# A change to a kernel

A Trainium2 kernel in raw Bass. Each change is traced through the code before it is run; then its result is given, and at the end why.

## The inputs

From the reference program:

~~~python
kernel_name = 'mk_decoder_preln_d1_seqx_r4_f9f6ab'
~~~

The reference program's inputs, by name, type and shape:

~~~text
x: float32 [8, 256, 256]
ctx_1024: float32 [8, 256, 256]
L0_attn_Wq: float32 [256, 256]
L0_attn_bq: float32 [256]
L0_attn_Wk: float32 [256, 256]
L0_attn_bk: float32 [256]
L0_attn_Wv: float32 [256, 256]
L0_attn_bv: float32 [256]
L0_attn_Wo: float32 [256, 256]
L0_attn_bo: float32 [256]
L0_xattn_Wq: float32 [256, 256]
L0_xattn_Wk: float32 [256, 256]
L0_xattn_Wv: float32 [256, 256]
L0_xattn_Wfc: float32 [256, 256]
L0_ffn_gamma: float32 [256]
L0_ffn_beta: float32 [256]
L0_ffn_Wg: float32 [8, 256]
L0_ffn_W1: float32 [8, 256, 1024]
L0_ffn_b1: float32 [8, 1024]
L0_ffn_W2: float32 [8, 1024, 256]
L0_ffn_b2: float32 [8, 256]
~~~

## The kernel

This version passes the check below. Parts that the changes do not touch are left out, as marked.

~~~python
import concourse.bass as bass
from concourse import mybir
from contextlib import ExitStack
NTOK = 2048
D = 256
F = 1024
E = 8
NI = 16
G = 256
NT = 23
NA = 2 * NT
NROW = NTOK + 128
CONSTS = {}
_at = 0
for _name, _n in (("ident", 128), ("lower", 128), ("ones", 128), ("block", 128), ("head", 8),
                  ("iotas", 128), ("iotaa", NA), ("tri", 64), ("thr", 8), ("tok1", 16),
                  ("iotae", 8), ("iotag", NT), ("m01", 2), ("spare", 1)):
    CONSTS[_name] = (_at, _at + _n)
    _at += _n
NCONST = _at
class Queue:
    def __init__(self, sem):
        self.sem = sem
        self.count = 0
        self.items = []
    def __call__(self, fn, *waits):
        self.count += 1
        self.items.append((fn, waits, (self.sem, 1)))
        return (self.sem, self.count)
    def dma(self, fn, slot, *waits):
        slot[1] += 16
        self.items.append((fn, waits, (slot[0], 16)))
        return (slot[0], slot[1])
    def wait(self, *waits):
        self.items.append((None, waits, None))
    def run(self, eng):
        met = []
        for fn, waits, inc in self.items:
            for sem, value in waits:
                if not any(s is sem and v >= value for s, v in met):
                    eng.wait_ge(sem, value)
                    met = [(s, v) for s, v in met if s is not sem] + [(sem, value)]
            if fn is not None:
                fn(eng).then_inc(*inc)
class Bank:
    def __init__(self, ap):
        self.ap = ap
        self.read = ()
def decoder_layer(nc, x, ctx_in, ctxT, aw, ab, awo, abo, xw, xwqT, xfc, ff, b1, b2, gb, wg, consts, out):
# ... lines 50 to 54 left out
    ALU = mybir.AluOpType
    ACT = mybir.ActivationFunctionType
    X = mybir.AxisListType.X
    P = 128
    with ExitStack() as top:
        phase = ExitStack()
        top.enter_context(phase)
        def sem(name):
            return top.enter_context(nc.semaphore(name))
        def sb(name, shape, dt=fp32, where=top):
            return where.enter_context(nc.sbuf_tensor(name, shape, dt))
        pe, act, dve, pool, sp = (Queue(sem(n)) for n in ("s_pe", "s_act", "s_dve", "s_pool", "s_sp"))
        def slot(name):
            return [sem(name), 0]
        banks = [Bank(top.enter_context(nc.psum_tensor(f"bank{i}", [P, 512], fp32))) for i in range(8)]
        logits = banks[7]
        turn = [0]
        def bank():
            b = banks[turn[0] % 7]
            turn[0] += 1
            return b
        xn_d = nc.dram_tensor("xn_rows", [NTOK, D], fp32, kind="Internal").ap()
        cs = sb("cs", [P, NCONST])
        eps = sb("eps", [P, 4])
# ... lines 79 to 86 left out
        def const(name):
            a, b = CONSTS[name]
            return cs[:, a:b]
        ident = const("ident")
        def pa(name, shape, dt=fp32):
            return sb(name, shape, dt, phase)
        xin = pa("xin", [P, NI, D])
        cin = [pa(f"cin{k}", [P, 2, D]) for k in range(3)]
        cT = [pa(f"cT{k}", [P, 2, 256]) for k in range(3)]
# ... lines 96 to 114 left out
        tq = pa("tq", [P, 512])
        tk = pa("tk", [P, 2, D])
        phq = [pa(f"phq{k}", [P, 2, 256]) for k in range(2)]
        phk = [pa(f"phk{k}", [P, 2, D]) for k in range(2)]
        va = [pa(f"va{k}", [P, 2, 2, 132]) for k in range(2)]
        kvb = [pa(f"kvb{k}", [P, 2, 136]) for k in range(2)]
        rn = pa("rn", [P, 2, 16])
# ... lines 122 to 128 left out
        x2T_l = [pa(f"x2T_l{k}", [P, 2, 256], f32r) for k in range(2)]
        cT_h = [pa(f"cT_h{k}", [P, 2, 256], f32r) for k in range(2)]
        cT_l = [pa(f"cT_l{k}", [P, 2, 256], f32r) for k in range(2)]
        junk = pa("junk", [P, D])
        vsb = [pa(f"vsb{k}", [P, 2, D]) for k in range(2)]
# ... lines 134 to 144 left out
        mv = [[pa(f"mv{k}{n}", [P, 2, 2]) for k in range(2)] for n in range(3)]
        rs = [[pa(f"rs{k}{n}", [P, 8]) for k in range(2)] for n in range(5)]
        T = {}
        dc = [slot(f"d_c{k}") for k in range(3)]
        dct = [slot(f"d_ct{k}") for k in range(3)]
        def load_ctx(b):
            k = b % 3
            T["c", b] = sp.dma(lambda e: e.dma_start(cin[k][:, :, :],
                                                     ctx_in[b * 256:(b + 1) * 256, :].rearrange("(i p) d -> p i d", p=P)),
                               dc[k], *T.get(("cin_free", k), ()))
            T["ct", b] = sp.dma(lambda e: e.dma_start(cT[k][:, :, :],
                                                      ctxT[:, b * 256:(b + 1) * 256].rearrange("(j p) n -> p j n", p=P)),
                                dct[k], *T.get(("cTb_free", k), ()))
        def load_w(q, dst, src, name):
            return q.dma(lambda e: e.dma_start(dst[:, :, :], src.rearrange("(j p) n -> p j n", p=P)), slot(name))
        t_x = []
        for q in range(4):
            def load_x(e, q=q):
                return e.dma_start(xin[:, 4 * q:4 * q + 4, :],
                                   x[q * 512:(q + 1) * 512, :].rearrange("(i p) d -> p i d", p=P))
            t_x.append(sp.dma(load_x, slot(f"d_x{q}")))
            if q == 0:
                t_cs = sp.dma(lambda e: e.dma_start(cs[:, :], consts), slot("d_cs"))
                t_aw = load_w(act, aw_f, aw, "d_aw")
                t_ab = act.dma(lambda e: e.dma_start(ab_f[:, :], ab.partition_broadcast(2)), slot("d_ab"))
                load_ctx(0)
                t_xw = load_w(act, xw_f, xw, "d_xw")
                t_fc = load_w(sp, xfc_f, xfc, "d_fc")
                t_xq = load_w(sp, xqT_f, xwqT, "d_xq")
                t_wo = load_w(sp, awo_f, awo, "d_wo")
                load_ctx(1)
            if q == 1:
                t_gb = sp.dma(lambda e: e.dma_start(xnT_sb[:, :, :], gb), slot("d_gb"))
                t_wg = load_w(sp, wg_f, wg, "d_wg")
                load_ctx(2)
        t_z = pool(lambda e: e.memset(zero[:, :], 0.0))
        t_ep = pool(lambda e: e.memset(eps[:, 0:1], -0.5))
        t_on = pool(lambda e: e.memset(one_f[:, :], 1.0))
        t_va = [pool(lambda e, k=k: e.memset(va[k][:, :, :, 128:129], 1.0)) for k in range(2)]
        pool(lambda e: e.memset(eps[:, 1:2], -1.0))
        t_m1 = pool(lambda e: e.memset(eps[:, 2:3], 1.0))
        t_sp = act.dma(lambda e: e.dma_start(out[NTOK:NROW, :], zero[:, :]), slot("d_sp"), t_z)
        one = dve(lambda e: e.tensor_copy(one_r[:, :], one_f[:, :]), t_on)
        def split(q_h, q_l, h, l, src, *w):
            th = q_h(lambda e: e.tensor_copy(h, src), *w)
            tl = q_l(lambda e: e.tensor_tensor(l, src, h.bitcast(fp32), ALU.subtract), th)
            return th, tl
        def norm1(b):
            k = b % 2
            for i in range(2):
                dve(lambda e, i=i: e.bn_stats(st[0][k][:, i, :], xin[:, 2 * b + i, :]), t_x[b // 2])
            for i in range(2):
                t = dve(lambda e, i=i: e.bn_aggr(mv[0][k][:, i, :], st[0][k][:, i, :]), (dve.sem, dve.count - 1))
            t = pool(lambda e: e.tensor_scalar(rs[0][k][:, 0:2], mv[0][k][:, :, 1], 1e-5, None, ALU.add), t)
            t = pool(lambda e: e.tensor_tensor(rs[0][k][:, 2:4], rs[0][k][:, 0:2],
                                               eps[:, 0:1].to_broadcast([P, 2]), ALU.pow), t, t_ep)
            for i in range(2):
                t2 = dve(lambda e, i=i: e.tensor_scalar(xln[k][:, i, :], xin[:, 2 * b + i, :], mv[0][k][:, i, 0:1],
                                                        rs[0][k][:, 2 + i:3 + i], ALU.subtract, ALU.mult),
                         t, *T.get(("xln_free", k), ()))
            T["xln", b] = t2
        norm1(0)
        t_awh, t_awl = split(dve, dve, aw_h[:, :, :], aw_l[:, :, :], aw_f[:, :, :], t_aw)
        t = dve(lambda e: e.tensor_scalar(ab_f[:, 0:512], ab_f[:, 0:512], 1.0, None, ALU.add), t_ab)
        t = dve(lambda e: e.tensor_copy(ab_h[:, :], ab_f[:, :]), t)
        t = dve(lambda e: e.tensor_tensor(ab_f[:, :], ab_f[:, :], ab_h[:, :].bitcast(fp32), ALU.subtract), t)
        t_b = dve(lambda e: e.tensor_scalar(ab_t[:, :], ab_h[:, :].bitcast(fp32), const("m01")[0:2, 0:1], None, ALU.mult), t, t_cs)
        t_bias = dve(lambda e: e.scalar_tensor_tensor(ab_r[:, :], ab_f[:, :], const("m01")[0:2, 1:2], ab_t[:, :],
                                                      ALU.mult, ALU.add), t_b)
        def transposes(src, dst, ready, b):
            def go(e):
                for j in range(2):
                    for i in range(2):
                        last = e.transpose(dst.ap[:, j * 256 + i * 128:j * 256 + i * 128 + 128],
                                           src[:, i, j * 128:(j + 1) * 128], ident)
                return last
            return pe(go, ready, t_cs, *dst.read)
        def ctx_split(b):
            k = b % 2
            th, tl = split(pool, pool, cT_h[k][:, :, :], cT_l[k][:, :, :], cT[b % 3][:, :, :], T["ct", b],
                           *T.get(("cT_free", k), ()))
            T["cTb_free", b % 3] = (tl,)
            T["cT", b] = (th, tl)
        ctx_split(0)
        t_xkh, t_xkl = split(dve, dve, xk_h[:, :, :], xk_l[:, :, :], xw_f[:, :, D:3 * D], t_xw)
        T["qm"] = []
        for k in range(2):
            T["qm"] += split(pool, pool, qm_h[k][:, :, 0:D], qm_l[k][:, :, 0:D], xw_f[:, :, 0:D], t_xw)
        def three(e, o, ah, al, bh, bl, terms, first, last):
            n = 3 * terms
            m = 0
            for t in range(terms):
                for a_, b_ in ((ah, bh), (ah, bl), (al, bh)):
                    r = e.matmul(o, a_(t), b_(t), start=first and m == 0, stop=last and m == n - 1)
                    m += 1
            return r
        def s0(b):
            k = b % 2
            bk = bank()
            t = transposes(xln[k], bk, T["xln", b], b)
            T["xln_free", k] = (t,)
            def post():
                th = act(lambda e: e.activation(xT_h[k][:, :, :], bk.ap[:, :], ACT.Copy), t, *T.get(("xT_free", k), ()))
                tl = dve(lambda e: e.tensor_tensor(xT_l[k][:, :, :], bk.ap[:, :].rearrange("p (j n) -> p j n", j=2),
                                                   xT_h[k][:, :, :].bitcast(fp32), ALU.subtract), th)
                bk.read = (th, tl)
                T["xT", b] = (th, tl)
            return post
        def s1(b):
            k = b % 2
            bq = bank()
            bkv = [bank(), bank()]
            def goq(e):
                for m in range(2):
                    o = bq.ap[:, m * 256:(m + 1) * 256]
                    c = slice(m * 128, (m + 1) * 128)
                    e.matmul(o, ab_r[:, c], one_r[:, :], start=True, stop=False)
                    last = three(e, o, lambda t: aw_h[:, t, c], lambda t: aw_l[:, t, c],
                                 lambda t: xT_h[k][:, t, :], lambda t: xT_l[k][:, t, :], 2, False, True)
                return last
            tq_ = pe(goq, t_awl, t_bias, one, *T["xT", b], *bq.read)
            tkv = []
            for i in range(2):
                def gokv(e, i=i):
                    o = bkv[i].ap[:, :]
                    c = slice(i * 128, (i + 1) * 128)
                    e.matmul(o, one_r[:, 0:128], ab_r[:, 256:768], start=True, stop=False)
                    return three(e, o, lambda t: xT_h[k][:, t, c], lambda t: xT_l[k][:, t, c],
                                 lambda t: aw_h[:, t, 256:768], lambda t: aw_l[:, t, 256:768], 2, False, True)
                tkv.append(pe(gokv, *bkv[i].read))
            T["xT_free", k] = (tkv[1],)
            def post():
                tm = dve(lambda e: e.tensor_scalar(tq[:, :], bq.ap[:, :], 1.0, None, ALU.min), tq_, *T.get("tq_free", ()))
                ta = act(lambda e: e.activation(tq[:, :], tq[:, :], ACT.Exp, bias=eps[:, 1:2]), tm, t_m1)
                td = dve(lambda e: e.tensor_tensor(phq[k][:, :, :].rearrange("p a n -> p (a n)"), tq[:, :], bq.ap[:, :], ALU.max),
                         ta, *T.get(("phq_free", k), ()))
                bq.read = (ta, td)
                T["tq_free"] = (td,)
                T["phq", b] = td
                tks = []
                for i in range(2):
                    ta = act(lambda e, i=i: e.activation(tk[:, i, :], bkv[i].ap[:, 0:D], ACT.Relu, bias=eps[:, 2:3], scale=-1.0),
                             tkv[i], *T.get("tk_free", ()))
                    ta = act(lambda e, i=i: e.activation(tk[:, i, :], tk[:, i, :], ACT.Exp, scale=-1.0), ta)
                    tv = act(lambda e, i=i: e.activation(va[k][:, i, :, 0:128],
                                                         bkv[i].ap[:, D:2 * D].rearrange("p (m n) -> p m n", m=2), ACT.Copy),
                             *T.get(("va_free", k), ()))
                    td = dve(lambda e, i=i: e.tensor_tensor(phk[k][:, i, :], tk[:, i, :], bkv[i].ap[:, 0:D], ALU.max), tv, *T.get(("phk_free", k), ()))
                    bkv[i].read = (tv, td)
                    tks += [tv, td]
                T["tk_free"] = (td,)
                T["phk", b] = tks
            return post
        def s2(b):
            k = b % 2
            bk = bank()
            def go(e):
                for m in range(2):
                    for i in range(2):
                        last = e.matmul(bk.ap[:, m * 132:m * 132 + 129], phk[k][:, i, m * 128:(m + 1) * 128],
                                        va[k][:, i, m, 0:129], start=i == 0, stop=i == 1)
                return last
            t = pe(go, *T["phk", b], *t_va, *bk.read)
            T["phk_free", k] = T["va_free", k] = (t,)
            def post():
                fr = T.get(("kvb_free", k), ())
                ts = []
                for m in range(2):
                    ts.append(dve(lambda e, m=m: e.tensor_tensor(kvb[k][:, m, 0:128], bk.ap[:, m * 132:m * 132 + 128],
                                                                 const("block"), ALU.mult), t, t_cs, *fr))
                    ts.append(dve(lambda e, m=m: e.tensor_scalar(kvb[k][:, m, 128:136], const("head"),
                                                                 bk.ap[:, m * 132 + 128:m * 132 + 129], None, ALU.mult)))
                bk.read = (ts[-1],)
                T["kvb", b] = ts[-1]
            return post
        def s3(b):
            k = b % 2
            bn = [bank(), bank()]
            tn = []
            for i in range(2):
                def go(e, i=i):
                    for m in range(2):
                        last = e.matmul(bn[i].ap[:, m * 136:(m + 1) * 136], phq[k][:, m, i * 128:(i + 1) * 128],
                                        kvb[k][:, m, :], start=True, stop=True)
                    return last
                tn.append(pe(go, T["phq", b], T["kvb", b], *bn[i].read))
            T["phq_free", k] = T["kvb_free", k] = (tn[1],)
            def post():
                for i in range(2):
                    v = bn[i].ap[:, 0:272].rearrange("p (m n) -> p m n", m=2)
                    t = dve(lambda e, i=i, v=v: e.tensor_scalar(rn[:, i, :].rearrange("p (m h) -> p m h", m=2), v[:, :, 128:136],
                                                           1e-6, None, ALU.add), tn[i])
                    t = dve(lambda e, i=i: e.reciprocal(rn2[:, i, :], rn[:, i, :]), t)
                    for m in range(2):
                        t2 = dve(lambda e, i=i, m=m, v=v: e.tensor_tensor(
                            at_s[k][:, i, m * 128:(m + 1) * 128].rearrange("p (h c) -> p h c", h=8),
                            v[:, m, 0:128].rearrange("p (h c) -> p h c", h=8),
                            rn2[:, i, m * 8:(m + 1) * 8].unsqueeze(2).to_broadcast([P, 8, 16]), ALU.mult),
                            t, *T.get(("at_free", k), ()))
                    bn[i].read = (t2,)
                T["at", b] = t2
            return post
        def s4(b):
            k = b % 2
            bk = bank()
            t = transposes(at_s[k], bk, T["at", b], b)
            T["at_free", k] = (t,)
            def post():
                ta = act(lambda e: e.activation(aT[k][:, :, :], bk.ap[:, :], ACT.Copy), t, *T.get(("aT_free", k), ()))
                bk.read = (ta,)
                T["aT", b] = ta
            return post
        def s5(b):
            k = b % 2
            bk = bank()
            def go(e):
                for i in range(2):
                    o = bk.ap[:, i * 256:(i + 1) * 256]
                    e.matmul(o, one_r[:, 0:128], ab_r[:, 768:1024], start=True, stop=False)
                    for j in range(2):
                        last = e.matmul(o, aT[k][:, j, i * 128:(i + 1) * 128], awo_f[:, j, :], start=False, stop=j == 1)
                return last
            t = pe(go, T["aT", b], t_wo, *bk.read)
            T["aT_free", k] = (t,)
            def post():
                td = dve(lambda e: e.tensor_tensor(x1[k][:, :, :], xin[:, 2 * b:2 * b + 2, :],
                                                   bk.ap[:, :].rearrange("p (i n) -> p i n", i=2), ALU.add),
                         t, *T.get(("x1_free", k), ()))
                bk.read = (td,)
                for i in range(2):
                    dve(lambda e, i=i: e.bn_stats(st[1][k][:, i, :], x1[k][:, i, :]), td)
                for i in range(2):
                    ts = dve(lambda e, i=i: e.bn_aggr(mv[1][k][:, i, :], st[1][k][:, i, :]), (dve.sem, dve.count - 1))
                ts = pool(lambda e: e.tensor_scalar(rs[1][k][:, 0:2], mv[1][k][:, :, 1], 1e-5, None, ALU.add), ts)
                ts = pool(lambda e: e.tensor_tensor(rs[1][k][:, 2:4], rs[1][k][:, 0:2],
                                                    eps[:, 0:1].to_broadcast([P, 2]), ALU.pow), ts)
                for i in range(2):
                    t2 = dve(lambda e, i=i: e.tensor_scalar(x2l[k][:, i, :], x1[k][:, i, :], mv[1][k][:, i, 0:1],
                                                            rs[1][k][:, 2 + i:3 + i], ALU.subtract, ALU.mult),
                             ts, *T.get(("x2l_free", k), ()))
                T["x2l", b] = t2
                tp = pool(lambda e: e.tensor_tensor(xc[k][:, :, :], x1[k][:, :, :], cin[b % 3][:, :, :], ALU.add),
                          td, T["c", b], *T.get(("xc_free", k), ()))
                T["xc", b] = tp
                T["cin_free", b % 3] = (tp,)
                T["x1_free", k] = (t2, tp)
            return post
        def s6(b):
            k = b % 2
            bk = bank()
            t = transposes(x2l[k], bk, T["x2l", b], b)
            T["x2l_free", k] = (t,)
            def post():
                th = act(lambda e: e.activation(x2T_h[k][:, :, :], bk.ap[:, :], ACT.Copy), t, *T.get(("x2T_free", k), ()))
                tl = dve(lambda e: e.tensor_tensor(x2T_l[k][:, :, :], bk.ap[:, :].rearrange("p (j n) -> p j n", j=2),
                                                   x2T_h[k][:, :, :].bitcast(fp32), ALU.subtract), th)
                bk.read = (th, tl)
                T["x2T", b] = (th, tl)
            return post
        def c1(b):
            k = b % 2
            bs = [bank(), bank()]
            tc = []
            for i in range(2):
                def go(e, i=i):
                    c = slice(i * 128, (i + 1) * 128)
                    return three(e, bs[i].ap[:, :], lambda t: cT_h[k][:, t, c], lambda t: cT_l[k][:, t, c],
                                 lambda t: xk_h[:, t, :], lambda t: xk_l[:, t, :], 2, True, True)
                tc.append(pe(go, *T["cT", b], t_xkl, *bs[i].read))
            T["cT_free", k] = (tc[1],)
            def post():
                r = rs[2][k]
                tv = []
                for i in range(2):
                    ta = act(lambda e, i=i: e.activation(junk[:, :], bs[i].ap[:, 0:D], ACT.Square, accum_out=r[:, i:i + 1]),
                             tc[i], *T.get("junk", ()))
                    T["junk"] = (ta,)
                    tv.append(act(lambda e, i=i: e.activation(vsb[k][:, i, :], bs[i].ap[:, D:2 * D], ACT.Copy),
                                  *T.get(("vsb_free", k), ())))
                t = pool(lambda e: e.tensor_scalar(r[:, 2:4], r[:, 0:2], 1e-24, None, ALU.max), tv[1])
                t = pool(lambda e: e.tensor_tensor(r[:, 4:6], r[:, 2:4], eps[:, 0:1].to_broadcast([P, 2]), ALU.pow), t)
                for i in range(2):
                    td = dve(lambda e, i=i: e.scalar_tensor_tensor(wkv[k][:, i, :], bs[i].ap[:, 0:D], r[:, 4 + i:5 + i],
                                                                   vsb[k][:, i, :], ALU.mult, ALU.mult),
                             t, tv[i], *T.get(("wkv_free", k), ()))
                    bs[i].read = (tv[i], td)
                T["vsb_free", k] = (td,)
                T["wkv", b] = td
            return post
        def c2(b):
            k = b % 2
            bk = bank()
            def go(e):
                for m in range(2):
                    for i in range(2):
                        last = e.matmul(bk.ap[:, m:m + 1], wkv[k][:, i, m * 128:(m + 1) * 128],
                                        const("ones")[:, 0:1], start=i == 0, stop=i == 1)
                return last
            t = pe(go, T["wkv", b], *bk.read)
            T["wkv_free", k] = (t,)
            def post():
                td = dve(lambda e: e.tensor_copy(kvc[:, k, :], bk.ap[:, 0:2]), t)
                bk.read = (td,)
                for m in range(2):
                    t2 = dve(lambda e, m=m: e.tensor_scalar(fcs[k][:, m, :], xfc_f[:, m, :], kvc[:, k, m:m + 1], None, ALU.mult),
                             td, t_fc, *T.get(("fcs_free", k), ()))
                T["fcs", b] = t2
            return post
        def c3(b):
            k = b % 2
            bk = bank()
            def go(e):
                for m in range(2):
                    for j in range(2):
                        last = e.matmul(bk.ap[:, m * 256:(m + 1) * 256], xqT_f[:, j, m * 128:(m + 1) * 128],
                                        fcs[k][:, j, :], start=j == 0, stop=j == 1)
                return last
            t = pe(go, T["fcs", b], t_xq, *bk.read)
            T["fcs_free", k] = (t,)
            def post():
                v = bk.ap[:, :].rearrange("p (j n) -> p j n", j=2)
                th = act(lambda e: e.activation(qm_h[k][:, :, D:2 * D], v, ACT.Copy), t, *T.get(("qm_free", k), ()))
                tl = dve(lambda e: e.tensor_tensor(qm_l[k][:, :, D:2 * D], v, qm_h[k][:, :, D:2 * D].bitcast(fp32),
                                                   ALU.subtract), th)
                bk.read = (th, tl)
                T["m", b] = (th, tl)
            return post
        dbase = [slot("d_b0"), slot("d_b1")]
        dxn = [slot("d_n0"), slot("d_n1")]
        def s7(b):
            k = b % 2
            bs = [bank(), bank()]
            tc = []
            for i in range(2):
                def go(e, i=i):
                    c = slice(i * 128, (i + 1) * 128)
                    return three(e, bs[i].ap[:, :], lambda t: x2T_h[k][:, t, c], lambda t: x2T_l[k][:, t, c],
                                 lambda t: qm_h[k][:, t, :], lambda t: qm_l[k][:, t, :], 2, True, True)
                tc.append(pe(go, *T["x2T", b], *T["m", b], *T["qm"], *bs[i].read))
            T["x2T_free", k] = T["qm_free", k] = (tc[1],)
            def post():
                r = rs[3][k]
                for i in range(2):
                    ta = act(lambda e, i=i: e.activation(junk[:, :], bs[i].ap[:, 0:D], ACT.Square, accum_out=r[:, i:i + 1]),
                             tc[i], *T.get("junk", ()))
                    T["junk"] = (ta,)
                t = pool(lambda e: e.tensor_scalar(r[:, 2:4], r[:, 0:2], 1e-24, None, ALU.max), ta)
                t = pool(lambda e: e.tensor_tensor(r[:, 4:6], r[:, 2:4], eps[:, 0:1].to_broadcast([P, 2]), ALU.pow), t)
                for i in range(2):
                    td = dve(lambda e, i=i: e.scalar_tensor_tensor(x2[k][:, i, :], bs[i].ap[:, D:2 * D], r[:, 4 + i:5 + i],
                                                                   xc[k][:, i, :], ALU.mult, ALU.add),
                             t, T["xc", b], *T.get(("x2_free", k), ()))
                    bs[i].read = (td,)
                T["xc_free", k] = (td,)
                for i in range(2):
                    dve(lambda e, i=i: e.bn_stats(st[2][k][:, i, :], x2[k][:, i, :]), (dve.sem, dve.count - 1))
                for i in range(2):
                    ts = dve(lambda e, i=i: e.bn_aggr(mv[2][k][:, i, :], st[2][k][:, i, :]), (dve.sem, dve.count - 1))
                r = rs[4][k]
                var = mv[2][k][:, :, 1]
                ts = pool(lambda e: e.tensor_scalar(r[:, 0:2], var, 1e-5, None, ALU.add), ts)
                ts = pool(lambda e: e.tensor_tensor(r[:, 2:4], r[:, 0:2], eps[:, 0:1].to_broadcast([P, 2]), ALU.pow), ts)
                tr = pool(lambda e: e.tensor_tensor(r[:, 4:6], r[:, 2:4], r[:, 2:4], ALU.mult), ts)
                ts = pool(lambda e: e.tensor_tensor(r[:, 4:6], r[:, 4:6], var, ALU.mult), tr)
                ts = pool(lambda e: e.tensor_scalar(r[:, 4:6], r[:, 4:6], 1e-5, None, ALU.add), ts)
                ts = pool(lambda e: e.tensor_tensor(r[:, 6:8], r[:, 4:6], eps[:, 0:1].to_broadcast([P, 2]), ALU.pow), ts)
                for i in range(2):
                    ty = dve(lambda e, i=i: e.tensor_scalar(y3[k][:, i, :], x2[k][:, i, :], mv[2][k][:, i, 0:1],
                                                            rs[4][k][:, 2 + i:3 + i], ALU.subtract, ALU.mult),
                             tr, *T.get(("y3_free", k), ()))
                for i in range(2):
                    tn = dve(lambda e, i=i: e.tensor_scalar(xn0[k][:, i, :], y3[k][:, i, :],
                                                            rs[4][k][:, 6 + i:7 + i], None, ALU.mult),
                             ts, ty, *T.get(("xn0_free", k), ()))
                T["xn0", b] = tn
                tb = pool(lambda e: e.tensor_tensor(base[k][:, :, :], x2[k][:, :, :], y3[k][:, :, :], ALU.add),
                          ty, *T.get(("base_free", k), ()))
                T["x2_free", k] = (tb, ty)
                T["y3_free", k] = (tb, tn)
                rows = slice(b * 256, (b + 1) * 256)
                T["outb", b] = sp.dma(lambda e: e.dma_start(out[rows, :].rearrange("(i p) d -> p i d", p=P), base[k][:, :, :]),
                                      dbase[k], tb)
                T["base_free", k] = (T["outb", b],)
                T["xnd", b] = sp.dma(lambda e: e.dma_start(xn_d[rows, :].rearrange("(i p) d -> p i d", p=P), xn0[k][:, :, :]),
                                     dxn[k], tn)
            return post
        def s8(b):
            k = b % 2
            bk = bank()
            t = transposes(xn0[k], bk, T["xn0", b], b)
            T["xn0_free", k] = (t, T["xnd", b])
            def post():
                for j in range(2):
                    ta = act(lambda e, j=j: e.activation(xnT[k][:, j, :], bk.ap[:, j * 256:(j + 1) * 256], ACT.Identity,
                                                         bias=beta(j), scale=gamma(j)),
                             t, t_gb, *T.get(("xnT_free", k), ()))
                bk.read = (ta,)
                T["xnT", b] = ta
            return post
        def s9(b):
            k = b % 2
            def go(e):
                for i in range(2):
                    for j in range(2):
                        c = (2 * b + i) * 8
                        last = e.matmul(logits.ap[:, c:c + 8], xnT[k][:, j, i * 128:(i + 1) * 128], wg_f[:, j, :],
                                        start=j == 0, stop=j == 1)
                return last
            T["lg", b] = pe(go, T["xnT", b], t_wg)
            T["xnT_free", k] = (T["lg", b],)
            return None
        waiting = []
        def flush(n=0):
            while len(waiting) > n:
                waiting.pop(0)()
        def do(stage, b):
            if 0 <= b < 8:
                post = stage(b)
                if post is not None:
                    waiting.append(post)
                flush(1)
            else:
                flush(0)
        for s in range(9):
            if 0 < s < 8:
                ctx_split(s)
            do(s0, s)
            do(s5, s - 1)
            do(s1, s)
            do(s6, s - 1)
            if 3 <= s + 2 < 8:
                load_ctx(s + 2)
            do(c1, s)
            do(s2, s)
            do(s7, s - 1)
            do(c2, s)
            do(s3, s)
            do(c3, s)
            do(s8, s - 1)
            if s < 7:
                norm1(s + 1)
            do(s4, s)
            flush(0)
            do(s9, s - 1)
        flush()
        ended = ((pe.sem, pe.count), (act.sem, act.count), (dve.sem, dve.count), (pool.sem, pool.count),
                 T["xnd", 6], T["xnd", 7], T["outb", 6], T["outb", 7], t_sp)
        phase.close()
        pool.wait(*ended)
        dve.wait(*ended)
        L = sb("L", [P, NI, E])
# ... lines 596 to 599 left out
        M = [sb(f"M{n}", [P, NI, E]) for n in range(2)]
# ... lines 601 to 629 left out
        def v(fn, *w):
            return dve(fn, (dve.sem, dve.count), *w)
        def bc(ap, n):
            return ap.unsqueeze(2).to_broadcast([P, ap.shape[1], n])
        def rep(ap, n):
            return ap.unsqueeze(1).to_broadcast([P, n, ap.shape[1]])
# ... lines 636 to 639 left out
        tl = v(lambda e: e.tensor_copy(L[:, :, :], logits.ap[:, 0:128].rearrange("p (i c) -> p i c", c=E)), T["lg", 7])
# ... lines 641 to 643 left out
        def onehot(src, top_, dst):
            v(lambda e: e.tensor_tensor(w1[:, :, :], src[:, :, :], bc(top_, E), ALU.is_equal))
            v(lambda e: e.scalar_tensor_tensor(w1[:, :, :], w1[:, :, :], -8.0, rep(const("iotae"), NI), ALU.mult, ALU.add))
            v(lambda e: e.tensor_reduce(id1[:, :], w1[:, :, :], X, ALU.min))
            v(lambda e: e.tensor_scalar(id1[:, :], id1[:, :], 8.0, None, ALU.add))
            return v(lambda e: e.tensor_tensor(dst[:, :, :], rep(const("iotae"), NI), bc(id1[:, :], E), ALU.is_equal))
# ... lines 650 to 657 left out
        def gorank(e):
            o = br.ap[:, 0:136].rearrange("p (i c) -> p i c", c=E)
            e.matmul(o, lowb[:, 0:128], Mb[:, :, :], start=True, stop=False)
            for i in range(NI):
                last = e.matmul(o[:, i + 1:NI + 1, :], lowb[:, 128:256],
                                Mb[:, i, :].unsqueeze(1).to_broadcast([P, NI - i, E]), start=False, stop=i == NI - 1)
            return last
# ... lines 665 to 686 left out
        br.read = (tpos,)
# ... lines 688 to 702 left out
        def goinv(e):
            for n in range(32):
                last = e.matmul(bi.ap[:, 0:3 * NA], ohB[:, n, :], mvv[:, n, :, :].rearrange("p a n -> p (a n)"),
                                start=n == 0, stop=n == 31)
            return last
        tinv = pe(goinv, toh, *bi.read)
        v(lambda e: e.tensor_copy(vt[:, :, :], bi.ap[:, 0:3 * NA].rearrange("p (a n) -> p a n", a=3)), tinv)
        bi.read = ((dve.sem, dve.count),)
# ... lines 711 to 737 left out
        U = {}
        regs = {}
        def load_w1(g):
            k = g % 2
            def go(e):
                regs[g] = e.value_load(tei[0:1, g:g + 1], min_val=0, max_val=E - 1)
                return e.dma_start(w1r[k][:, :], ff[bass.ds(regs[g], 1), :, 0:2048].rearrange("a p n -> (a p) n"))
            U["w1r", g] = sp.dma(go, dw1[k], t_te, *(ended if g < 2 else ()), *U.get(("w1r_free", k), ()))
            U["bs", g] = sp.dma(lambda e: e.dma_start(bs_[g % 3][:, :],
                                                      ff[bass.ds(regs[g], 1), :, 4096:4104 + D].rearrange("a p n -> (a p) n")),
                                dbs[g % 3], *U.get(("bs_free", g % 3), ()))
        def load_w2(g):
            k = g % 2
            U["w2r", g] = sp.dma(lambda e: e.dma_start(w2r[k][:, :],
                                                       ff[bass.ds(regs[g], 1), :, 2048:4096].rearrange("a p n -> (a p) n")),
                                 dw2[k], *U.get(("w2r_free", k), ()))
        def gather(g):
            k = g % 3
            U["xg", g] = []
            for i in range(2):
                U["xg", g].append(pool.dma(lambda e, i=i: e.indirect_dma_start(
                    out=xg[k][:, i, :], out_offset=None, in_=xn_d[:, :],
                    in_offset=bass.IndirectOffsetOnAxis(ap=idxg[:, 2 * g + i:2 * g + i + 1], axis=0)),
                    dg[2 * k + i], t_ig, *(ended if g < 3 else ()), *U.get(("xg_free", k), ())))
        def split_w(which, g, part):
            raw, h, l = (w1r, w1h, w1l) if which == "w1" else (w2r, w2h, w2l)
            k = g % 2
            c = slice(part * 1024, part * 1024 + 1024)
            th = act(lambda e: e.activation(h[k][:, c], raw[k][:, c], ACT.Copy), U[which + "r", g], *U.get((which + "_free", k), ()))
            tl = dve(lambda e: e.tensor_tensor(l[k][:, c], raw[k][:, c], h[k][:, c].bitcast(fp32), ALU.subtract), th)
            U[which, g, part] = (th, tl)
            U[which + "r_free", k] = (tl,)
# ... lines 770 to 772 left out
            def go(e):
                for j in range(2):
                    for i in range(2):
                        last = e.transpose(bk.ap[:, j * 256 + i * 128:j * 256 + i * 128 + 128],
                                           xg[g % 3][:, i, j * 128:(j + 1) * 128], ident)
                return last
# ... lines 779 to 792 left out
            def go(e):
                for m in range(2):
                    c = slice((2 * q + m) * 128, (2 * q + m + 1) * 128)
                    last = three(e, bk.ap[:, m * 256:(m + 1) * 256], lambda t: w(w1h)[:, t, c], lambda t: w(w1l)[:, t, c],
                                 lambda t: xh[k][:, t, :], lambda t: xl[k][:, t, :], 2, True, True)
                return last
# ... lines 799 to 818 left out
            def go(e):
                c = slice(i * 128, (i + 1) * 128)
                return three(e, bk.ap[:, 0:D], lambda t: hh[k][:, t, c], lambda t: hl[k][:, t, c],
                             lambda t: w(w2h)[:, t, :], lambda t: w(w2l)[:, t, :], 8, True, True)
# ... lines 823 to 877 left out
    def put(name, v):
        a, b = CONSTS[name]
        c[:, a:b] = v
# ... lines 881 to 895 left out
def kernel(**inputs):
# ... lines 897 to 929 left out
    args = [nc.dram_tensor(k, v.shape, mb.dt.from_np(v.dtype), kind="ExternalInput").ap() for k, v in arrays.items()]
    args.append(nc.dram_tensor("y_", (NROW, D), mb.dt.float32, kind="ExternalOutput").ap())
# ... lines 932 to 935 left out
~~~

## The check

Each version is built for the chip and then run in the instruction-level simulator with its race detector on. The run must end, and the outputs must be finite and agree with the reference within bounds. A version can fail by a data race, a semaphore race, a deadlock, NaN or inf, wrong values, a read of memory that it has not written, or a refusal by the build. The simulator fills memory that was never written with NaN and refuses most reads of bytes that still belong to an earlier tile.

## Change 1, to the kernel above

~~~diff
--- before.py
+++ after.py
@@ -152,6 +152,8 @@
             T["c", b] = sp.dma(lambda e: e.dma_start(cin[k][:, :, :],
                                                      ctx_in[b * 256:(b + 1) * 256, :].rearrange("(i p) d -> p i d", p=P)),
                                dc[k], *T.get(("cin_free", k), ()))
+        def load_ctxT(b):
+            k = b % 3
             T["ct", b] = sp.dma(lambda e: e.dma_start(cT[k][:, :, :],
                                                       ctxT[:, b * 256:(b + 1) * 256].rearrange("(j p) n -> p j n", p=P)),
                                 dct[k], *T.get(("cTb_free", k), ()))
@@ -167,15 +169,18 @@
                 t_cs = sp.dma(lambda e: e.dma_start(cs[:, :], consts), slot("d_cs"))
                 t_aw = load_w(act, aw_f, aw, "d_aw")
                 t_ab = act.dma(lambda e: e.dma_start(ab_f[:, :], ab.partition_broadcast(2)), slot("d_ab"))
+                load_ctxT(0)
                 load_ctx(0)
                 t_xw = load_w(act, xw_f, xw, "d_xw")
                 t_fc = load_w(sp, xfc_f, xfc, "d_fc")
                 t_xq = load_w(sp, xqT_f, xwqT, "d_xq")
                 t_wo = load_w(sp, awo_f, awo, "d_wo")
+                load_ctxT(1)
                 load_ctx(1)
             if q == 1:
                 t_gb = sp.dma(lambda e: e.dma_start(xnT_sb[:, :, :], gb), slot("d_gb"))
                 t_wg = load_w(sp, wg_f, wg, "d_wg")
+                load_ctxT(2)
                 load_ctx(2)
         t_z = pool(lambda e: e.memset(zero[:, :], 0.0))
         t_ep = pool(lambda e: e.memset(eps[:, 0:1], -0.5))
@@ -198,12 +203,17 @@
             t = pool(lambda e: e.tensor_scalar(rs[0][k][:, 0:2], mv[0][k][:, :, 1], 1e-5, None, ALU.add), t)
             t = pool(lambda e: e.tensor_tensor(rs[0][k][:, 2:4], rs[0][k][:, 0:2],
                                                eps[:, 0:1].to_broadcast([P, 2]), ALU.pow), t, t_ep)
+            T["rs0", b] = t
+        def norm1b(b):
+            k = b % 2
+            t = T["rs0", b]
             for i in range(2):
                 t2 = dve(lambda e, i=i: e.tensor_scalar(xln[k][:, i, :], xin[:, 2 * b + i, :], mv[0][k][:, i, 0:1],
                                                         rs[0][k][:, 2 + i:3 + i], ALU.subtract, ALU.mult),
                          t, *T.get(("xln_free", k), ()))
             T["xln", b] = t2
         norm1(0)
+        norm1b(0)
         t_awh, t_awl = split(dve, dve, aw_h[:, :, :], aw_l[:, :, :], aw_f[:, :, :], t_aw)
         t = dve(lambda e: e.tensor_scalar(ab_f[:, 0:512], ab_f[:, 0:512], 1.0, None, ALU.add), t_ab)
         t = dve(lambda e: e.tensor_copy(ab_h[:, :], ab_f[:, :]), t)
@@ -221,7 +231,7 @@
             return pe(go, ready, t_cs, *dst.read)
         def ctx_split(b):
             k = b % 2
-            th, tl = split(pool, pool, cT_h[k][:, :, :], cT_l[k][:, :, :], cT[b % 3][:, :, :], T["ct", b],
+            th, tl = split(dve, pool, cT_h[k][:, :, :], cT_l[k][:, :, :], cT[b % 3][:, :, :], T["ct", b],
                            *T.get(("cT_free", k), ()))
             T["cTb_free", b % 3] = (tl,)
             T["cT", b] = (th, tl)
@@ -249,11 +259,10 @@
                                                    xT_h[k][:, :, :].bitcast(fp32), ALU.subtract), th)
                 bk.read = (th, tl)
                 T["xT", b] = (th, tl)
-            return post
-        def s1(b):
+            return [post]
+        def s1q(b):
             k = b % 2
             bq = bank()
-            bkv = [bank(), bank()]
             def goq(e):
                 for m in range(2):
                     o = bq.ap[:, m * 256:(m + 1) * 256]
@@ -263,6 +272,19 @@
                                  lambda t: xT_h[k][:, t, :], lambda t: xT_l[k][:, t, :], 2, False, True)
                 return last
             tq_ = pe(goq, t_awl, t_bias, one, *T["xT", b], *bq.read)
+            def part1():
+                tm = dve(lambda e: e.tensor_scalar(tq[:, :], bq.ap[:, :], 1.0, None, ALU.min), tq_, *T.get("tq_free", ()))
+                T["tq"] = act(lambda e: e.activation(tq[:, :], tq[:, :], ACT.Exp, bias=eps[:, 1:2]), tm, t_m1)
+            def part2():
+                td = dve(lambda e: e.tensor_tensor(phq[k][:, :, :].rearrange("p a n -> p (a n)"), tq[:, :], bq.ap[:, :], ALU.max),
+                         T["tq"], *T.get(("phq_free", k), ()))
+                bq.read = (td,)
+                T["tq_free"] = (td,)
+                T["phq", b] = td
+            return [part1, part2]
+        def s1k(b):
+            k = b % 2
+            bkv = [bank(), bank()]
             tkv = []
             for i in range(2):
                 def gokv(e, i=i):
@@ -273,28 +295,25 @@
                                  lambda t: aw_h[:, t, 256:768], lambda t: aw_l[:, t, 256:768], 2, False, True)
                 tkv.append(pe(gokv, *bkv[i].read))
             T["xT_free", k] = (tkv[1],)
-            def post():
-                tm = dve(lambda e: e.tensor_scalar(tq[:, :], bq.ap[:, :], 1.0, None, ALU.min), tq_, *T.get("tq_free", ()))
-                ta = act(lambda e: e.activation(tq[:, :], tq[:, :], ACT.Exp, bias=eps[:, 1:2]), tm, t_m1)
-                td = dve(lambda e: e.tensor_tensor(phq[k][:, :, :].rearrange("p a n -> p (a n)"), tq[:, :], bq.ap[:, :], ALU.max),
-                         ta, *T.get(("phq_free", k), ()))
-                bq.read = (ta, td)
-                T["tq_free"] = (td,)
-                T["phq", b] = td
-                tks = []
+            tv = []
+            def part1():
                 for i in range(2):
                     ta = act(lambda e, i=i: e.activation(tk[:, i, :], bkv[i].ap[:, 0:D], ACT.Relu, bias=eps[:, 2:3], scale=-1.0),
                              tkv[i], *T.get("tk_free", ()))
-                    ta = act(lambda e, i=i: e.activation(tk[:, i, :], tk[:, i, :], ACT.Exp, scale=-1.0), ta)
-                    tv = act(lambda e, i=i: e.activation(va[k][:, i, :, 0:128],
-                                                         bkv[i].ap[:, D:2 * D].rearrange("p (m n) -> p m n", m=2), ACT.Copy),
-                             *T.get(("va_free", k), ()))
-                    td = dve(lambda e, i=i: e.tensor_tensor(phk[k][:, i, :], tk[:, i, :], bkv[i].ap[:, 0:D], ALU.max), tv, *T.get(("phk_free", k), ()))
-                    bkv[i].read = (tv, td)
-                    tks += [tv, td]
+                    act(lambda e, i=i: e.activation(tk[:, i, :], tk[:, i, :], ACT.Exp, scale=-1.0), ta)
+                    tv.append(act(lambda e, i=i: e.activation(va[k][:, i, :, 0:128],
+                                                              bkv[i].ap[:, D:2 * D].rearrange("p (m n) -> p m n", m=2), ACT.Copy),
+                                  *T.get(("va_free", k), ())))
+            def part2():
+                tks = []
+                for i in range(2):
+                    td = dve(lambda e, i=i: e.tensor_tensor(phk[k][:, i, :], tk[:, i, :], bkv[i].ap[:, 0:D], ALU.max),
+                             tv[i], *T.get(("phk_free", k), ()))
+                    bkv[i].read = (td,)
+                    tks += [tv[i], td]
                 T["tk_free"] = (td,)
                 T["phk", b] = tks
-            return post
+            return [part1, part2]
         def s2(b):
             k = b % 2
             bk = bank()
@@ -316,7 +335,7 @@
                                                                  bk.ap[:, m * 132 + 128:m * 132 + 129], None, ALU.mult)))
                 bk.read = (ts[-1],)
                 T["kvb", b] = ts[-1]
-            return post
+            return [post]
         def s3(b):
             k = b % 2
             bn = [bank(), bank()]
@@ -343,7 +362,7 @@
                             t, *T.get(("at_free", k), ()))
                     bn[i].read = (t2,)
                 T["at", b] = t2
-            return post
+            return [post]
         def s4(b):
             k = b % 2
             bk = bank()
@@ -353,7 +372,7 @@
                 ta = act(lambda e: e.activation(aT[k][:, :, :], bk.ap[:, :], ACT.Copy), t, *T.get(("aT_free", k), ()))
                 bk.read = (ta,)
                 T["aT", b] = ta
-            return post
+            return [post]
         def s5(b):
             k = b % 2
             bk = bank()
@@ -378,17 +397,19 @@
                 ts = pool(lambda e: e.tensor_scalar(rs[1][k][:, 0:2], mv[1][k][:, :, 1], 1e-5, None, ALU.add), ts)
                 ts = pool(lambda e: e.tensor_tensor(rs[1][k][:, 2:4], rs[1][k][:, 0:2],
                                                     eps[:, 0:1].to_broadcast([P, 2]), ALU.pow), ts)
+                T["rs1", b] = ts
+            def part2():
                 for i in range(2):
                     t2 = dve(lambda e, i=i: e.tensor_scalar(x2l[k][:, i, :], x1[k][:, i, :], mv[1][k][:, i, 0:1],
                                                             rs[1][k][:, 2 + i:3 + i], ALU.subtract, ALU.mult),
-                             ts, *T.get(("x2l_free", k), ()))
+                             T["rs1", b], *T.get(("x2l_free", k), ()))
                 T["x2l", b] = t2
                 tp = pool(lambda e: e.tensor_tensor(xc[k][:, :, :], x1[k][:, :, :], cin[b % 3][:, :, :], ALU.add),
-                          td, T["c", b], *T.get(("xc_free", k), ()))
+                          t2, T["c", b], *T.get(("xc_free", k), ()))
                 T["xc", b] = tp
                 T["cin_free", b % 3] = (tp,)
                 T["x1_free", k] = (t2, tp)
-            return post
+            return [post, part2]
         def s6(b):
             k = b % 2
             bk = bank()
@@ -400,7 +421,7 @@
                                                    x2T_h[k][:, :, :].bitcast(fp32), ALU.subtract), th)
                 bk.read = (th, tl)
                 T["x2T", b] = (th, tl)
-            return post
+            return [post]
         def c1(b):
             k = b % 2
             bs = [bank(), bank()]
@@ -423,6 +444,10 @@
                                   *T.get(("vsb_free", k), ())))
                 t = pool(lambda e: e.tensor_scalar(r[:, 2:4], r[:, 0:2], 1e-24, None, ALU.max), tv[1])
                 t = pool(lambda e: e.tensor_tensor(r[:, 4:6], r[:, 2:4], eps[:, 0:1].to_broadcast([P, 2]), ALU.pow), t)
+                T["rs2", b] = (t, *tv)
+            def part2():
+                r = rs[2][k]
+                t, *tv = T["rs2", b]
                 for i in range(2):
                     td = dve(lambda e, i=i: e.scalar_tensor_tensor(wkv[k][:, i, :], bs[i].ap[:, 0:D], r[:, 4 + i:5 + i],
                                                                    vsb[k][:, i, :], ALU.mult, ALU.mult),
@@ -430,7 +455,7 @@
                     bs[i].read = (tv[i], td)
                 T["vsb_free", k] = (td,)
                 T["wkv", b] = td
-            return post
+            return [post, part2]
         def c2(b):
             k = b % 2
             bk = bank()
@@ -449,7 +474,7 @@
                     t2 = dve(lambda e, m=m: e.tensor_scalar(fcs[k][:, m, :], xfc_f[:, m, :], kvc[:, k, m:m + 1], None, ALU.mult),
                              td, t_fc, *T.get(("fcs_free", k), ()))
                 T["fcs", b] = t2
-            return post
+            return [post]
         def c3(b):
             k = b % 2
             bk = bank()
@@ -468,7 +493,7 @@
                                                    ALU.subtract), th)
                 bk.read = (th, tl)
                 T["m", b] = (th, tl)
-            return post
+            return [post]
         dbase = [slot("d_b0"), slot("d_b1")]
         dxn = [slot("d_n0"), slot("d_n1")]
         def s7(b):
@@ -490,6 +515,10 @@
                     T["junk"] = (ta,)
                 t = pool(lambda e: e.tensor_scalar(r[:, 2:4], r[:, 0:2], 1e-24, None, ALU.max), ta)
                 t = pool(lambda e: e.tensor_tensor(r[:, 4:6], r[:, 2:4], eps[:, 0:1].to_broadcast([P, 2]), ALU.pow), t)
+                T["rs3", b] = t
+            def part2():
+                r = rs[3][k]
+                t = T["rs3", b]
                 for i in range(2):
                     td = dve(lambda e, i=i: e.scalar_tensor_tensor(x2[k][:, i, :], bs[i].ap[:, D:2 * D], r[:, 4 + i:5 + i],
                                                                    xc[k][:, i, :], ALU.mult, ALU.add),
@@ -500,14 +529,17 @@
                     dve(lambda e, i=i: e.bn_stats(st[2][k][:, i, :], x2[k][:, i, :]), (dve.sem, dve.count - 1))
                 for i in range(2):
                     ts = dve(lambda e, i=i: e.bn_aggr(mv[2][k][:, i, :], st[2][k][:, i, :]), (dve.sem, dve.count - 1))
-                r = rs[4][k]
+                r4 = rs[4][k]
                 var = mv[2][k][:, :, 1]
-                ts = pool(lambda e: e.tensor_scalar(r[:, 0:2], var, 1e-5, None, ALU.add), ts)
-                ts = pool(lambda e: e.tensor_tensor(r[:, 2:4], r[:, 0:2], eps[:, 0:1].to_broadcast([P, 2]), ALU.pow), ts)
-                tr = pool(lambda e: e.tensor_tensor(r[:, 4:6], r[:, 2:4], r[:, 2:4], ALU.mult), ts)
-                ts = pool(lambda e: e.tensor_tensor(r[:, 4:6], r[:, 4:6], var, ALU.mult), tr)
-                ts = pool(lambda e: e.tensor_scalar(r[:, 4:6], r[:, 4:6], 1e-5, None, ALU.add), ts)
-                ts = pool(lambda e: e.tensor_tensor(r[:, 6:8], r[:, 4:6], eps[:, 0:1].to_broadcast([P, 2]), ALU.pow), ts)
+                ts = pool(lambda e: e.tensor_scalar(r4[:, 0:2], var, 1e-5, None, ALU.add), ts)
+                ts = pool(lambda e: e.tensor_tensor(r4[:, 2:4], r4[:, 0:2], eps[:, 0:1].to_broadcast([P, 2]), ALU.pow), ts)
+                tr = pool(lambda e: e.tensor_tensor(r4[:, 4:6], r4[:, 2:4], r4[:, 2:4], ALU.mult), ts)
+                ts = pool(lambda e: e.tensor_tensor(r4[:, 4:6], r4[:, 4:6], var, ALU.mult), tr)
+                ts = pool(lambda e: e.tensor_scalar(r4[:, 4:6], r4[:, 4:6], 1e-5, None, ALU.add), ts)
+                ts = pool(lambda e: e.tensor_tensor(r4[:, 6:8], r4[:, 4:6], eps[:, 0:1].to_broadcast([P, 2]), ALU.pow), ts)
+                T["rs4", b] = (tr, ts)
+            def part3():
+                tr, ts = T["rs4", b]
                 for i in range(2):
                     ty = dve(lambda e, i=i: e.tensor_scalar(y3[k][:, i, :], x2[k][:, i, :], mv[2][k][:, i, 0:1],
                                                             rs[4][k][:, 2 + i:3 + i], ALU.subtract, ALU.mult),
@@ -527,7 +559,7 @@
                 T["base_free", k] = (T["outb", b],)
                 T["xnd", b] = sp.dma(lambda e: e.dma_start(xn_d[rows, :].rearrange("(i p) d -> p i d", p=P), xn0[k][:, :, :]),
                                      dxn[k], tn)
-            return post
+            return [post, part2, part3]
         def s8(b):
             k = b % 2
             bk = bank()
@@ -540,7 +572,7 @@
                              t, t_gb, *T.get(("xnT_free", k), ()))
                 bk.read = (ta,)
                 T["xnT", b] = ta
-            return post
+            return [post]
         def s9(b):
             k = b % 2
             def go(e):
@@ -552,41 +584,40 @@
                 return last
             T["lg", b] = pe(go, T["xnT", b], t_wg)
             T["xnT_free", k] = (T["lg", b],)
-            return None
-        waiting = []
-        def flush(n=0):
-            while len(waiting) > n:
-                waiting.pop(0)()
+            return []
+        after = []
         def do(stage, b):
-            if 0 <= b < 8:
-                post = stage(b)
-                if post is not None:
-                    waiting.append(post)
-                flush(1)
-            else:
-                flush(0)
-        for s in range(9):
-            if 0 < s < 8:
-                ctx_split(s)
+            new = stage(b) if 0 <= b < 8 else []
+            for parts in after:
+                parts.pop(0)()
+            after[:] = [parts for parts in after if parts]
+            if new:
+                after.append(new)
+        for s in range(-1, 10):
+            if 3 <= s + 3 < 8:
+                load_ctxT(s + 3)
+            if 3 <= s + 1 < 8:
+                load_ctx(s + 1)
             do(s0, s)
             do(s5, s - 1)
-            do(s1, s)
+            do(s1q, s)
+            if 0 < s + 1 < 8:
+                ctx_split(s + 1)
+            do(s8, s - 2)
+            do(s1k, s)
             do(s6, s - 1)
-            if 3 <= s + 2 < 8:
-                load_ctx(s + 2)
-            do(c1, s)
+            do(c1, s + 1)
+            if 0 < s + 1 < 8:
+                norm1(s + 1)
+            do(s9, s - 2)
             do(s2, s)
             do(s7, s - 1)
-            do(c2, s)
+            if 0 < s + 1 < 8:
+                norm1b(s + 1)
+            do(c2, s + 1)
             do(s3, s)
-            do(c3, s)
-            do(s8, s - 1)
-            if s < 7:
-                norm1(s + 1)
+            do(c3, s + 1)
             do(s4, s)
-            flush(0)
-            do(s9, s - 1)
-        flush()
         ended = ((pe.sem, pe.count), (act.sem, act.count), (dve.sem, dve.count), (pool.sem, pool.count),
                  T["xnd", 6], T["xnd", 7], T["outb", 6], T["outb", 7], t_sp)
         phase.close()
~~~

### Trace

1. Hunks in order.
- `load_ctx` is split: `load_ctxT` loads `cT[b%3]` (sem `dct`), `load_ctx` loads `cin[b%3]` (sem `dc`); both are called in the setup.
- `norm1` ends at `T["rs0", b]`; `norm1b` writes `xln`.
- `ctx_split` writes `cT_h` on DVE, `cT_l` still on Pool.
- `s1` becomes `s1q` (one bank, `tq`, `phq`) and `s1k` (two banks, `tk`, `va`, `phk`); the `.read` tuples shrink to `(td,)`.
- `s1q`, `s1k`, `s5` and `c1` get two parts, `s7` three, with `r4` for `rs[4][k]`; the other stages return `[post]`, and `s9` returns `[]`.
- `tp` in `s5` waits for `t2` instead of `td`.
- `do` calls the new stage, pops one part of each older entry, then appends. `waiting` and `flush` go.
- The loop runs s = -1..9 with c1, c2, c3 for block s+1, s8 and s9 for block s-2.

2. Does every `T[...]` key exist when read? A stage's part n runs in the n-th following `do`, after that `do`'s PE work is queued.
- s0's post runs in s5's `do`; `s1q` then reads `T["xT"]`.
- s1q parts run in the s8 and s1k calls. s1k parts run in the s6 and c1 calls, before `s2` reads `T["phk"]`.
- s5 parts run in the s1q and s8 calls, before `s6` reads `T["x2l"]`.
- c1 parts run in the s9 and s2 calls, before `c2`. c2's post runs in the s3 call, before `c3`.
- s2's post runs in the s7 call, before `s3`; s3's in the c3 call, before `s4`; s4's in the next s0 call, before `s5`.
- s7 parts run in the c2, s3 and c3 calls; `s8` reads `T["xn0"]` an iteration later.
An out-of-range block gives `new = []` but still pops, so edges keep this spacing.

3. Edges. s=-1: only c1(0), c2(0), c3(0) run; `ctx_split(0)`, `norm1(0)`, `norm1b(0)` came in the setup. s=0: `ctx_split(1)` precedes `c1(1)`. s=4: loads `cT` 7 and `cin` 5. s=8: s5(7), s6(7), s7(7). s=9: s8(7), its post in the s1k call, then s9(7). `T["lg",7]`, `T["outb",7]` and `T["xnd",7]` exist before `ended`, and `after` is empty.

4. Can a bank be taken again before its `.read` is set? Rotation is modulo 7. s1k takes 2, s6 1, c1 2: five allocations before s1k's part2 sets `.read`. s7 takes 2, c2 1, s3 2: also five. s1q: 1+1+2 = four. c1: 2+0+1 = three. All are below seven. A middle trip takes 17 banks, so assignments move but this distance remains.

5. Are the shortened read tuples enough? `bq` is read by `tm` and `td`, both DVE; Exp reads only `tq` and `eps`, both in SBUF. `bkv[i]` is read on ACT by Relu and Copy; `td` waits for `tv[i]`, so `(td,)` covers them. ACT and DVE queues are strict FIFO according to the Trainium skill's PSUM page, and the counts are put on engine instructions. ACT and DVE do not meet in a bank either: c1's DVE reads wait `tv[i]`, and s7's wait the Pool value behind both Squares.

6. Context buffers. `load_ctxT(3)` at s=0 reuses `cT[0]` and waits `cTb_free` from `ctx_split(0)`. A middle one, b=5 at s=2, reuses `cT[2]`, freed by `ctx_split(2)` at s=1. `load_ctx(3)` at s=2 waits `tp` of s5(0), queued at s=1; b=7 at s=6 waits s5(4), from s=5. `tl` on Pool waits only `th`, but `th` on DVE waited `T["ct",b]` and `cT_free`, so DMA landing and the old PE reads are covered. Both `dct` and `dc` are re-incremented only after a consumer has passed the previous full count.

7. Is the constant load ordered before c2(0), now ahead of the first transpose on PE? `c2` reads `const("ones")` and waits `T["wkv",0]` only. On DVE, `t_b` waited `t_cs`, and `t_xkh`/`t_xkl` come after it; c1(0) on PE waits `t_xkl`. The constants have landed. Likewise `eps[:,0:1]`: Pool waited `t_ep` in `norm1(0)` before c1's pow. ACT waits `t_m1` in s1q part1 before s1k's Relu uses `eps[:,2:3]`.

8. Moved cross-attention against old readers: c3(s+1) rewrites `qm_h[k]`, `qm_l[k]`, whose parity is that of s7(s-1). `do(s7, s-1)` comes first and sets `qm_free`; c3's post waits it on ACT and DVE follows through `th`. Had c3 preceded s7, this would race; it does not. `fcs_free`, `wkv_free` and `vsb_free` come from block b-2. `junk` is chained on ACT by `T["junk"]`.

9. Scalars now alive across other stages. `mv[0][k]`, `rs[0][k]` are read by `norm1b(s+1)` in the same iteration, next written at s+2. Pool's read of `mv` precedes DVE's next write, since `norm1b` waited Pool. `rs[1]`, `mv[1]` close through x2l's wait on `T["rs1", b]`. For `rs[2]` and `rs[3]`, Pool reads lie behind DVE results that PE later waits on before the next ACT write. For `rs[4]`, `mv[2]`: `ty` waits `tr`, `tn` waits `ts`.

10. Same-engine reads. The `dve.count - 1` waits stay adjacent to their producers: in `norm1` nothing enters between stats and aggr; in s7 part2 the first bn_stats waits for STT 0, the second for STT 1. `gokv` names no xT wait, yet PE already waited in `goq`; s8's transposes between change nothing.

11. Single buffers and outputs. `tq` waits `tq_free`, `tk` waits `tk_free` from the previous block's part2. `xn0[k]` waits `xn0_free`, set by s8(b-2) in iteration b, before s7(b) part3 in b+1. `base_free` waits its store. `x1_free` holds `t2` and `tp`.

12. Deadlock and build. Every wait names an item already queued in Python order, so no cycle can form. DVE writing `cT_h` by tensor_copy into an f32r tile is the form used for `aw_h`. Space is unchanged. Whether omitted phase-two lines (`layer1`, `layer2`) use `flush` or `waiting` is not visible.

13. Weighing: no fault found. The riskiest new access is c2(0)'s read of `const("ones")`, closed by `t_b ... t_cs` on DVE ahead of `t_xkl`; next is c3's write to `qm`, closed by `qm_free`. A pass is forecast.

Verdict before the run: it passes the check (chance of passing: 88 in 100).

### Result

The version passed the check.

## Why change 1 passed

A near version failed with a data race:

~~~text
RaceCondition: Single-core race (core 0)
WRITE(cin0) without proper synchronization with prior op WRITE(cin0) that updates d_c0 to 16, but this WRITE only waited on d_c0 >= 0. Both are SDMA packets (numbered per (queue, engine) ring, over the whole run, in the order their producers registered them): prior is packets on HWDGE queue of SP (qSPDynamicHW) engines 0,1,2,3,4,5,6,7,8,9,10,11,12,13,14,15 (#2 on engine 0); current is packets on HWDGE queue of SP (qSPDynamicHW) engines 0,1,2,3,4,5,6,7,8,9,10,11,12,13,14,15 (#16 on engine 0): same ring (engine 0), but no packet from #2 up to (not including) #16 carries DMB or WB, and a bit on t [cut]
[cut]
~~~

From that version to this one (the hunks that bear on the fault; 3 others are left out):

~~~diff
--- before.py
+++ after.py
@@ -153,4 +153,6 @@
                                                      ctx_in[b * 256:(b + 1) * 256, :].rearrange("(i p) d -> p i d", p=P)),
                                dc[k], *T.get(("cin_free", k), ()))
+        def load_ctxT(b):
+            k = b % 3
             T["ct", b] = sp.dma(lambda e: e.dma_start(cT[k][:, :, :],
                                                       ctxT[:, b * 256:(b + 1) * 256].rearrange("(j p) n -> p j n", p=P)),
@@ -590,6 +595,8 @@
                 after.append(new)
         for s in range(-1, 10):
-            if 0 <= s + 3 < 8 and s + 3 > 2:
-                load_ctx(s + 3)
+            if 3 <= s + 3 < 8:
+                load_ctxT(s + 3)
+            if 3 <= s + 1 < 8:
+                load_ctx(s + 1)
             do(s0, s)
             do(s5, s - 1)
~~~

A context load moved too early was the easiest way to break this. `T.get(("cin_free", k), ())` returns an empty tuple when no reader of `cin[k]` has been queued yet, so the load then has no wait at all. `cin[0]` is read for block 0 by `tp` in `part2` of `s5`, which is queued in iteration s=1 and sets `cin_free`.

The near version called `load_ctx(s + 3)`, so block 3 was requested at s=0, before that key existed. Its message shows this: the second WRITE to `cin0` "only waited on d_c0 >= 0", while the first raises `d_c0` to 16.

This version separates the two loads. `load_ctx(s + 1)` requests block 3 at s=2, after `tp` was queued at s=1. `tp` itself waits for `T["c", b]`, so the wait on it covers both the first DMA's landing and the last read. `load_ctxT(s + 3)` may stay early, because `ctx_split(0)` in the setup has already set `cTb_free`, and later splits run one iteration before the reload.

The rule comes from the code. The Trainium skill's DMA page adds that two DMAs on one queue are not ordered, so SP's issue order would not have saved the near version.

On a chip. No chip run of this version is shown, and a pass in the simulator leaves that open.

The trace in hindsight. The forecast was right. Step 6 decided it: it places `load_ctx(3)` at s=2 and `tp` of `s5(0)` at s=1, and checks b=7 at s=6 against `s5(4)` at s=5. These counts hold, as do the five, five, four and three bank allocations and the 17 per middle trip.

Step 8 is false in "Had c3 preceded s7, this would race": placed directly before it, c3's `post` would be popped only after `s7` had been called and had set `qm_free`.

Step 12 leaves the omitted phase-two lines open; the pass shows that this build does not fail on them.

To carry over. When a software pipeline is re-timed and free-tokens are fetched with a default of no wait, check for each buffer separately that its last reader is queued in Python order before the reload asks for the token, starting with the first reuse.
